# A change to a kernel

A Trainium2 kernel in raw Bass. Each change is traced through the code before it is run; then its result is given, and at the end why.

## The inputs

From the reference program:

~~~python
kernel_name = 'mk_gnn_preln_d1_gnn_r8_da53ee'
_drawn_inputs = setup_inputs
def setup_inputs(seed: int=0):
    np.random.seed(seed)
    _w = jnp.asarray
    def _rec_inputs():
        import jax
        import jax.numpy as jnp
        _gk = jax.random.key(seed)
        x = -0.000202 + 1 * jax.random.normal(jax.random.fold_in(_gk, 1), (6250, 128), jnp.float32)
        src = jax.random.randint(jax.random.fold_in(_gk, 2), (200000,), 0, 6250, jnp.int32)
        dst = jnp.minimum((6250 * jax.random.uniform(jax.random.fold_in(_gk, 3), (200000,)) ** 2.0).astype(jnp.int32), 49999)
        _o = jnp.argsort(dst, stable=True)
        src = src[_o]
        dst = dst[_o]
        return (x, src, dst)
    x, src, dst = _rec_inputs()
    def _L0_gnn_setup():
        import jax, jax.numpy as jnp
        import numpy as np
        N_NODES = 6250
        N_EDGES = 50000
        IN_DIM = 128
        HIDDEN = 128
        OUT_DIM = 128
        MIX = 4
        def _gelu(x):
            return jax.nn.gelu(x, approximate=False)
        key = jax.random.key(seed)
        ks = jax.random.split(key, 8)
        X = jax.random.normal(ks[0], (N_NODES, IN_DIM), dtype=jnp.float32)
        edge_index = jax.random.randint(ks[1], (2, N_EDGES), 0, N_NODES, dtype=jnp.int64)
        s = lambda fan_in: 1.0 / np.sqrt(fan_in)
        W1 = jax.random.uniform(ks[2], (HIDDEN, IN_DIM), jnp.float32, -s(IN_DIM), s(IN_DIM))
        b1 = jax.random.uniform(ks[3], (HIDDEN,), jnp.float32, -s(IN_DIM), s(IN_DIM))
        WA = jax.random.uniform(ks[4], (HIDDEN, HIDDEN), jnp.float32, -s(HIDDEN), s(HIDDEN))
        WB = jax.random.uniform(ks[5], (MIX, HIDDEN), jnp.float32, -s(HIDDEN), s(HIDDEN))
        W2 = jax.random.uniform(ks[6], (OUT_DIM, 2 * HIDDEN), jnp.float32, -s(2 * HIDDEN), s(2 * HIDDEN))
        b2 = jax.random.uniform(ks[7], (OUT_DIM,), jnp.float32, -s(2 * HIDDEN), s(2 * HIDDEN))
        return {'X': X, 'edge_index': edge_index, 'W1': W1, 'b1': b1, 'WA': WA, 'WB': WB, 'W2': W2, 'b2': b2}
    _L0_gnn_all = _L0_gnn_setup()
    _L0_gnn_in = {k: v for k, v in _L0_gnn_all.items() if k in ('W1', 'b1', 'WA', 'WB', 'W2', 'b2')}
    del _L0_gnn_all
    return {'x': x, 'src': src, 'dst': dst, 'L0_gnn_W1': _L0_gnn_in['W1'], 'L0_gnn_b1': _L0_gnn_in['b1'], 'L0_gnn_WA': _L0_gnn_in['WA'], 'L0_gnn_WB': _L0_gnn_in['WB'], 'L0_gnn_W2': _L0_gnn_in['W2'], 'L0_gnn_b2': _L0_gnn_in['b2']}
def setup_inputs(seed=0):
    import zlib
    import numpy as np
    out = dict(_drawn_inputs(seed))
    spreads = {}
    factors = {'L0_gnn_b1': 6.811, 'L0_gnn_WA': 8.0, 'L0_gnn_WB': 8.0}
    for name, (base, spread) in spreads.items():
        noise = np.random.default_rng([zlib.crc32(name.encode()), seed]).standard_normal(out[name].shape)
        drawn = base * np.exp(spread * noise) if base else spread * noise
        out[name] = jnp.asarray(drawn.astype(out[name].dtype))
    for name, factor in factors.items():
        out[name] = (out[name] * factor).astype(out[name].dtype)
    return out
~~~

## The kernel

This version passes the check below. Parts that the changes do not touch are left out, as marked.

~~~python
import concourse.bass as bass
from concourse import mybir
from contextlib import ExitStack
P = 128
N = 6250
E = 200000
D = 128
MIX = 4
PL = MIX + 1
SPL = 3
NT = -(-N // P)
NCH = -(-NT // 4)
EARLY = 10
AHEAD = 6
CBUFS = 3
NN = NT * P
ET = 1568
GP = 112
GC = ET // GP
PAD_DST = 1 << 20
EPS = 1e-5
RSQRT_BITS = 0x5F3759DF
EDGE = [0, 100, 400, 698, 996, 1294, 1536]
K = len(EDGE) - 1
WIDE = [EDGE[k + 1] - EDGE[k] for k in range(K)]
FROM = [0, 191, 388, 516, 617, 705]
TO = [204, 404, 528, 630, 717, 781]
GSZ = [6, 3, 2, 2, 2, 1]
CWS = [10, 10, 10, 10, 10, 8]
CW = max(CWS)
S = K - 1
LOWEST = EDGE[2]
PITCH = [max(WIDE[2::2]), LOWEST]
SW = max(WIDE[2:])
GROUPS = [(TO[k] - FROM[k]) // GSZ[k] for k in range(K)]
ORDER = list(range(K - 1, -1, -1))
TILE0 = {k: sum(TO[j] - FROM[j] for j in ORDER[:ORDER.index(k)]) for k in ORDER}
GROUP0 = {k: sum(GROUPS[j] for j in ORDER[:ORDER.index(k)]) for k in ORDER}
CTT = sum(TO[k] - FROM[k] for k in range(K))
CGG = sum(GROUPS)
EXACT = 256
GUARD = 8192.0
D0 = EDGE[K]
DT = D0 // P
G0 = 768
G1 = 1564
G = 2
W = 24
TG = G1 - G0
NG = TG // G
NA = N - D0 + W
R = 8
ROW = 140
PITCH_R = 198
TP = 2 * (D + MIX)
NP = 1 + SPL * MIX
SLOT = PL * W
EV = MIX + 2
EV_LAST = 2 * MIX
EV_BANK = [2, 4, 5, 6]
MB = 3
EB = 4
HA = 6
HB = 4
LEAD = 16
CROW = LEAD + SPL * MIX * D
CB = 4
AB = 7
NAB = NT // AB
WROWS = MIX * SPL
PRE = 30
GATHERS = [36, 68, 76, 76, 76, 66]
LOW_GROUPS = [0, 14, 13, 7, 0, 0]
assert sum(GATHERS) == NG and len(GATHERS) == S + 1 and DT * P == D0
assert sum(LOW_GROUPS) == GROUPS[0] and len(LOW_GROUPS) == S + 1
GPS = 4
U = GPS * G
STEPS = ET // U
NGG = ET // G
PASSES = -(-N // W)
NACC = N + W
MS = 3
class Count:
    def __init__(self, chunk, index, number, first):
        self.chunk = chunk
        self.index = index
        self.number = number
        self.first = first
        self.size = GSZ[chunk]
        self.key = TILE0[chunk] + GSZ[chunk] * index
class Slot:
    def __init__(self, stage, at, unit, gathers, counts):
        self.stage = stage
        self.at = at
        self.unit = unit
        self.gathers = gathers
        self.counts = counts
def share(n, q, slots):
    return range(n * q // slots, n * (q + 1) // slots) if 0 <= q < slots else range(0)
def weave(a, b):
    at = [((i + 0.5) / len(part), n, x) for n, part in enumerate((a, b)) for i, x in enumerate(part)]
    return [x for _, _, x in sorted(at)]
# ... lines 103 to 123 left out
SLOTS = schedule()
KEYS = [c.key + t for slot in SLOTS for c in slot.counts for t in range(c.size)]
BUILT = [sum(len(slot.counts) for slot in SLOTS if slot.stage < s) for s in range(S + 1)]
def half(k):
    return k % 2 if k else 1
def first_column(k):
    return EDGE[1] if k % 2 else 0
def moving(k):
    return (0, LOWEST) if k == 1 else (first_column(k), first_column(k) + WIDE[k])
def sum_columns(k):
    n = moving(k)[1] - moving(k)[0]
    banks = MIX if k == 1 else 2
    return [(m, n // banks * m, n // banks * (m + 1)) for m in range(banks)]
def gnn_kernel(nc, x, src_e, dst_e, dst_g, w1t, b1, wat, wbt, w2t, b2, out):
    f32 = mybir.dt.float32
    i32 = mybir.dt.int32
# ... lines 140 to 142 left out
    ALU = mybir.AluOpType
    ACT = mybir.ActivationFunctionType
    AX = mybir.AxisListType
    ctx = ExitStack()
    with ctx:
        def sb(name, shape, dt=f32):
            return ctx.enter_context(nc.sbuf_tensor(name, shape, dt))
        def sem(name):
            return ctx.enter_context(nc.semaphore(name))
        def dram(name, shape, dt=f32):
            return nc.dram_tensor(name, shape, dt, kind="Internal").ap()
# ... lines 154 to 162 left out
        HALF = NT * PITCH[0] // 2
        ACC0 = HALF + NT * PITCH[1] // 2
        big = sb("big", [P, ACC0 + PL * NA])
        def at(first, size):
            return big[:, first:first + size]
        counts = [at(b * HALF, NT * PITCH[b] // 2).bitcast(bf16).rearrange("p (a n) -> p a n", n=PITCH[b]) for b in (0, 1)]
# ... lines 169 to 171 left out
        QW = 3104 + R * PITCH_R + CTT + -(-CTT // 2) + HA * NT * CW // 2 + MIX * SW
# ... lines 173 to 179 left out
        KA_WORDS = -(-CTT // 2)
# ... lines 181 to 184 left out
        stage = q[:, STAGE0:STAGE0 + MIX * SW].rearrange("p (m n) -> p m n", m=MIX)
        sstage = sb("sstage", [NP, LOWEST])
        src_g = sb("src_g", [P, TG], i32)
        dloc_g = sb("dloc_g", [P, TG], bf16)
        base_g = sb("base_g", [1, NG], i16)
        base_c = sb("base_c", [1, CGG], i16)
        hot_b = sb("hot_b", [P, 2, HB, P], bf16)
        eq = sb("eq", [P, EB, G, W], bf16)
        mask = sb("mask", [P, MB, G, MIX, W])
        iota_a = sb("iota_a", [P, NT * CW], f16)
        iota_b = sb("iota_b", [P, P], bf16)
        iota = sb("iota", [P, W])
        zero = sb("zero", [P, P], bf16)
        zero_w = zero[:, 0:2].bitcast(f32)
        ones = sb("ones", [P, 1])
        edge_t = sb("edge_t", [P, 2 * K + 2])
        shifts = sb("shifts", [P, 2], i32)
        wb_sb = sb("wb_sb", [P, MIX])
        b1_sb = sb("b1_sb", [P, 1])
        most_p = sb("most_p", [P, 1 + NAB])
        smax = sb("smax", [1, K])
        marks = sb("marks", [1, 8])
        flag = sb("flag", [1, 1], i32)
        span = sb("span", [1, 1], i32)
        done = sb("done", [P, 3])
        def pro(first, size):
            return at(first, size)
        work = pro(HALF, 12 * 512).rearrange("p (k n) -> p k n", k=12)
        z = [work[:, i, :].rearrange("p (a d) -> p a d", d=D) for i in (0, 1)]
        hn = [work[:, i, :] for i in (2, 3)]
        ht = [work[:, i, :] for i in (4, 5, 6)]
        gu = [work[:, i, :] for i in (7, 8)]
        gh = [work[:, i, :] for i in (9, 10)]
        stats = work[:, 11, 0:6 * NT].rearrange("p (a s) -> p a s", s=6)
        newton = work[:, 11, 6 * NT:7 * NT]
        WORK1 = HALF + 12 * 512
        ident = pro(WORK1, P)
        w1_sb = pro(WORK1 + P, D)
# ... lines 223 to 229 left out
        TAIL = [CBUFS * 4 * MIX * D, CBUFS * 4 * CROW // 2, 2 * 4 * ROW, 32, GC * P]
# ... lines 231 to 240 left out
        EARLY_ZERO = [ACC0, TAIL0 - 2 * GC]
        LAST = range(NCH - CBUFS, NCH)
        ZEROED = 3 + 2 * CBUFS
        C3_WORDS = 4 * CROW // 2
        dst_r = q[:, 0:ET].bitcast(i32)
        tmin_b = q[:, ET:2 * ET].bitcast(i32)
        src_r = q[:, 2 * ET:2 * ET + TO[K - 1]].bitcast(i32)
        assert 2 * ET + TO[K - 1] <= KEY0
        S0 = max(TO[k] - FROM[k] for k in range(K))
        scr = [q[:, STAGE0 + S0 * i:STAGE0 + S0 * (i + 1)] for i in range(3)]
        low_g = q[:, STAGE0 + 3 * S0:STAGE0 + 3 * S0 + NG]
        assert 3 * S0 + NG <= MIX * SW
        tmin_r = q[0:1, KEY0:KEY0 + ET].bitcast(i32)
        tmax_r = q[0:1, KEY0 + ET:KEY0 + 2 * ET].bitcast(i32)
        most_r = q[0:1, KEY0 + 2 * ET:KEY0 + 2 * ET + P]
        assert KEY0 + 2 * ET + P <= STAGE0 + MIX * SW
        FR = max(CGG, NG)
        frow = [big[0:1, MIX * D0 + FR * i:MIX * D0 + FR * (i + 1)] for i in range(2)]
        assert MIX * D0 + 2 * FR <= HALF
        acc_g = at(0, PL * NACC).rearrange("p (m n) -> p m n", m=PL)
        GEN0 = PL * NACC
        src_a = at(GEN0, ET).bitcast(i32)
        dloc_a = at(GEN0 + ET, ET)
        tmin_a = at(GEN0 + 2 * ET, ET).bitcast(i32)
        low_a = at(GEN0 + 3 * ET, NGG)
        base_a = big[0:1, GEN0 + 3 * ET + NGG:GEN0 + 3 * ET + NGG + NGG // 2].bitcast(i16)
        tmax_a = q[0:1, KEY0:KEY0 + ET].bitcast(i32)
        wide_a = q[0:1, KEY0 + ET:KEY0 + ET + NGG].bitcast(i32)
        assert GEN0 + 3 * ET + NGG + NGG // 2 <= ACC0 + PL * NA
        idx = src_g[:, 0:U]
        x_own = at(HALF, NT * D).rearrange("p (a d) -> p a d", d=D)
        weights = q[0:WROWS, 0:NN // 2].bitcast(bf16)
        sums_n = q[:, NN // 2:NN // 2 + NP * NT].rearrange("p (m a) -> p m a", m=NP)
        assert NN // 2 + NP * NT <= KEY0
        res = q[:, KEY0:KEY0 + 8 * D].rearrange("p (b a d) -> p b a d", b=2, a=4)
        fa = [q[:, KEY0 + 8 * D + 4 * P * i:KEY0 + 8 * D + 4 * P * (i + 1)] for i in (0, 1)]
        E1 = KEY0 + 16 * D
        weights_n = q[:, E1:E1 + MIX * NT].rearrange("p (m a) -> p m a", m=MIX)
# ... lines 279 to 287 left out
        ps = ctx.enter_context(nc.psum_tensor("ps", [P, 8, 512], f32))
        XQ = [0, 4, 16, 32, NT]
        XP = len(XQ) - 1
# ... lines 291 to 297 left out
        consts = sem("consts")
# ... lines 299 to 349 left out
        unit_done = sem("unit_done")
# ... lines 351 to 363 left out
        moved = sem("moved")
        cleared = sem("cleared")
# ... lines 366 to 384 left out
        GBANKS = (0, 7, 1)
        def group_psum(g, c0, c1):
            first = SLOT * (g % 2)
            return ps[:, GBANKS[g // 2 % 2], first + c0:first + c1]
        block = ctx.enter_context(nc.Block())
        def tiles(c):
            return range(4 * c, min(4 * c + 4, NT))
        def cols(c):
            return slice(512 * c, 512 * c + P * len(tiles(c)))
        def x_part(c):
            return next(i for i in range(XP) if 4 * c < XQ[i + 1])
        ETILES = [(a, min(a + 4, DT)) for a in range(0, DT, 4)] + [(a, min(a + 4, NT)) for a in range(DT, NT, 4)]
        NE = len(ETILES)
        NDENSE = -(-DT // 4)
        def agg(c, m0, m1):
            a0, a1 = ETILES[c]
            if c < NDENSE:
                return dn[:, m0:m1, P * a0:P * a1]
            return acc[:, m0:m1, P * a0 - D0:P * a1 - D0]
        def general_path(eng, step):
            eng.wait_ge(general_ready, 1)
            widest = eng.value_load(span[0:1, 0:1], min_val=0, max_val=N)
            with eng.Fori(0, PASSES) as w:
                with eng.If(widest >= w * W):
                    with eng.Fori(0, STEPS) as i:
                        step(i, w * STEPS + i)
        def flagged(eng):
            eng.wait_ge(flag_ready, 1)
            return eng.value_load(flag[0:1, 0:1], min_val=0, max_val=1)
        def count_wait(k):
            if k == 0:
                return 1
            r = (K - 1 - k) // 2
            return (1 if k % 2 == (K - 1) % 2 else NAB) + NAB * r
        @block.sync
        def _(sp):
# ... lines 421 to 436 left out
            sp.wait_ge(st_bounds, 32)
            sp.dma_start(tmin_b, bounds[0:1, :].to_broadcast([P, ET])).then_inc(ld_base, 16)
            for c in range(NCH + 3):
                if c < NCH:
# ... lines 441 to 456 left out
            for u in range(S * NT):
# ... lines 458 to 461 left out
                if u >= CB:
                    sp.wait_ge(unit_done, u - CB + 1)
                sp.dma_start(cbuf[:, u % CB, :], parts[:, a, :]).then_inc(cbuf_loaded[u % CB], 16)
                if s >= 2 and a == 4:
# ... lines 466 to 469 left out
                if s == S and a == 18:
# ... lines 471 to 473 left out
                    sp.dma_start(tmax_r, bounds[1:2, :]).then_inc(rows_loaded, 16)
                    sp.wait_ge(most_ready, NAB + 1)
                    sp.dma_start(most_d.rearrange("(p a) -> p a", a=1), most_p[:, NAB:NAB + 1]).then_inc(most_stored, 16)
                if s == S and a == 24:
                    sp.wait_ge(most_stored, 16)
# ... lines 479 to 486 left out
            with sp.If(flagged(sp) >= 1):
                sp.wait_ge(unit_done, S * NT)
                sp.wait_ge(added, NG)
                sp.wait_ge(dn_loaded, 16 * (S - 1))
                sp.wait_ge(dense_stored, 32 * (S - 1) + 16)
                sp.dma_start(src_a, src_e).then_inc(ld_general, 16)
                sp.dma_start(dloc_a.bitcast(i32), dst_e).then_inc(ld_general, 16)
                sp.dma_start(tmin_a, bounds[0:1, :].to_broadcast([P, ET])).then_inc(ld_general, 16)
                sp.dma_start(tmax_a, bounds[1:2, :]).then_inc(ld_general, 16)
                sp.wait_ge(general_gelu, MIX)
                sp.dma_start(dense_d, acc_g[:, 0:MIX, 0:D0]).then_inc(general_stored, 16)
                sp.dma_start(rest_d, acc_g[:, :, D0:NACC]).then_inc(general_stored, 16)
                sp.dma_start(sums_d[:, 0:D0], acc_g[0:NP, MIX, 0:D0]).then_inc(general_stored, 16)
                sp.wait_ge(general_stored, 48)
                sp.dma_start(dn, dense_d).then_inc(general_loaded, 16)
# ... lines 502 to 505 left out
            sp.wait_ge(dense_stored, 32 * (S - 1) + 16)
            sp.dma_start(sums_d[:, D0:NN], acc[0:NP, MIX, 0:NN - D0]).then_inc(sums_stored, 16)
            sp.sem_inc(edges_done, 1)
            sp.wait_ge(sums_stored, 16)
            sp.dma_start(sums_n, sums_d.rearrange("r (p a) -> p r a", a=NT)).then_inc(sums_loaded, 16)
            sp.wait_ge(unit_done, S * NT)
            sp.wait_ge(own_stored, 16 * NCH)
            for i in range(4):
# ... lines 514 to 521 left out
            for c in range(NE):
                a0, a1 = ETILES[c]
                sp.wait_ge(res_ready, c + 1)
                sp.dma_start(out[:, a0:a1, :], res[:, c % 2, 0:a1 - a0, :]).then_inc(res_stored[c % 2], 16)
            sp.wait_ge(res_stored[0], 16 * ((NE + 1) // 2))
            sp.wait_ge(res_stored[1], 16 * (NE // 2))
        @block.gpsimd
        def _(pool):
            pool.memset(ident, 0.0).then_inc(consts, 1)
            pool.iota(iota[:, :], [[1, W]], base=0, channel_multiplier=0,
                      allow_small_or_imprecise_dtypes=True).then_inc(consts, 1)
            pool.iota(iota_a[:, :], [[1, NT * CW]], base=0, channel_multiplier=0,
                      allow_small_or_imprecise_dtypes=True).then_inc(consts, 1)
            pool.iota(iota_b[:, :], [[1, P]], base=0, channel_multiplier=0,
                      allow_small_or_imprecise_dtypes=True).then_inc(consts, 1)
            pool.wait_ge(consts, 4)
            pool.affine_select(out=ident, in_=ident, compare_op=ALU.not_equal, fill=1.0,
                               base=0, pattern=[[-1, P]], channel_multiplier=1).then_inc(consts, 1)
            pool.memset(ones[:, :], 1.0).then_inc(consts, 1)
            pool.memset(zero[:, :], 0.0).then_inc(consts, 1)
            for k in range(K + 1):
                pool.memset(edge_t[:, k:k + 1], float(EDGE[k])).then_inc(smalls, 1)
            for k in range(K):
                pool.memset(edge_t[:, K + 2 + k:K + 3 + k], float(EDGE[k + 1] - CWS[k])).then_inc(smalls, 1)
            pool.memset(edge_t[:, K + 1:K + 2], float(RSQRT_BITS)).then_inc(smalls, 1)
            pool.memset(shifts[:, 0:1], 1).then_inc(smalls, 1)
            pool.memset(shifts[:, 1:2], P.bit_length() - 1).then_inc(smalls, 1)
# ... lines 549 to 566 left out
                    def part(s):
                        return row_b[:, b % 2, 0:k, TP + 1 + MIX * s:TP + 1 + MIX * (s + 1)]
# ... lines 569 to 589 left out
            pool.wait_ge(keys_ready, 1)
            pool.memset(ring[:, :, ROW:PITCH_R], 0.0).then_inc(ring_padded, 1)
            for t in range(TG):
                if t >= R and t % G == 0:
# ... lines 594 to 599 left out
                def step(i, n):
                    for j in range(GPS):
                        pool.wait_ge(idx_ready, GPS * n + j + 1)
                        pool.nop(nofuse=True)
                        for s in range(G * j, G * j + G):
                            pool.indirect_dma_start(
                                out=ring[:, s, 0:ROW], out_offset=None, in_=table,
                                in_offset=bass.IndirectOffsetOnAxis(ap=idx[:, s:s + 1], axis=0),
                            ).then_inc(gathered[s], 16)
# ... lines 609 to 613 left out
            pool.affine_select(out=unit, in_=unit, compare_op=ALU.not_equal, fill=1.0,
                               base=0, pattern=[[-1, P]], channel_multiplier=1).then_inc(chosen, 1)
            pool.affine_select(out=choose[:, :, :], in_=choose[:, :, :], compare_op=ALU.is_ge, fill=0.0,
                               base=0, pattern=[[-SPL, MIX], [0, P]], channel_multiplier=1).then_inc(chosen, 1)
            pool.wait_ge(chosen, 4)
            pool.affine_select(out=choose[:, :, :], in_=choose[:, :, :], compare_op=ALU.is_ge, fill=0.0,
                               base=SPL - 1, pattern=[[SPL, MIX], [0, P]], channel_multiplier=-1).then_inc(chosen, 1)
            for c in range(NE):
                pool.wait_ge(prod_ready, 2 * c + 2)
                pool.tensor_tensor(agg(c, 0, 2), agg(c, 0, 2), agg(c, 2, 4), ALU.add).then_inc(pair_ready, 1)
        @block.scalar
        def _(act):
            def normalise(c):
                act.wait_ge(stats_ready, x_part(c) + 1)
                if c >= 2:
                    act.wait_ge(zt_ready, c - 1)
                for j, a in enumerate(tiles(c)):
                    last = nc.scalar.activation(z[c % 2][:, j, :], x_sb[:, a, :], ACT.Identity,
                                                scale=rstd[:, a:a + 1], bias=mv[:, a, 0:1])
                last.then_inc(z_ready, 1)
            def clear(b, a0, a1, c0=0):
                rows = at(b * HALF + a0 * PITCH[b] // 2, (a1 - a0) * PITCH[b] // 2)
                rows = rows.rearrange("p (a n) -> p a n", n=PITCH[b] // 2)[:, :, c0 // 2:]
                nc.scalar.activation(rows, zero_w[:, 0:1, None].to_broadcast([P, a1 - a0, (PITCH[b] - c0) // 2]),
                                     ACT.Copy).then_inc(counts_clear[b], 1)
            def wipe(first, size):
                nc.scalar.activation(at(first, size), zero_w[:, 0:1].to_broadcast([P, size]),
                                     ACT.Copy).then_inc(late_zeroed, 1)
            normalise(0)
            act.wait_ge(ld_w, 80)
            for c in range(NCH + 6):
# ... lines 645 to 670 left out
                    k = len(tiles(b))
                    act.wait_ge(rows_ready, b + 1)
                    if b >= 2:
                        act.wait_ge(row_stored[b % 2], 16 * (b // 2))
                        act.wait_ge(products_made, b - 1)
                    nc.scalar.activation(row[:, b % 2, 0:k, 0:D],
                                         ps[:, 4 + b % 2, 0:P * k].rearrange("p (a d) -> p a d", d=D),
                                         ACT.Copy).then_inc(h_copied, 1)
                if c == NCH + 2:
                    act.wait_ge(consts, 7)
                    act.wait_ge(own_ready, NCH)
                    act.wait_ge(b2_added, NCH)
                    act.wait_ge(stats_ready, XP)
                    clear(1, 0, NT)
                if 5 <= c < NCH + 5:
                    b = c - 5
                    k = len(tiles(b))
                    act.wait_ge(products_made, b + 1)
                    act.wait_ge(row_set, 3)
# ... lines 690 to 713 left out
            def hot_batch(b):
                n = min(HB, CTT - HB * b)
                if b >= 2:
                    act.wait_ge(counted, HB * (b - 1))
                for i in range(n):
                    t = KEYS[HB * b + i]
                    last = nc.scalar.activation(hot_b[:, b % 2, i, :], iota_b[:, :], ACT.Abs, bias=nkey_b[:, t:t + 1])
                last.then_inc(off_ready, 1)
                act.wait_ge(off_ready, b + 1)
                nc.scalar.activation(hot_b[:, b % 2, 0:n, :], hot_b[:, b % 2, 0:n, :], ACT.Relu,
                                     bias=ones[:, :], scale=-1.0).then_inc(hot_b_ready, 1)
            def evacuate(b, to):
                n = moving(b)[1] - moving(b)[0]
                for m in range(MIX):
                    nc.scalar.activation(to[:, m, 0:n], ps[:, 3 + m, 0:n], ACT.Gelu).then_inc(evacuated, 1)
                    for _, c0, c1 in sum_columns(b)[m:m + 1]:
                        nc.scalar.activation(sstage[:, c0:c1], ps[0:NP, 3 + m, n:n + c1 - c0],
                                             ACT.Copy).then_inc(evacuated, 1)
# ... lines 732 to 737 left out
            for i, slot in enumerate(SLOTS):
                s = slot.stage
                k = K - s
                if s >= 2 and slot.at == 0:
                    b = k + 1
                    act.wait_ge(unit_done, NT * (s - 1))
                    if s >= 3:
                        act.wait_ge(dense_stored, 32 * (s - 2))
# ... lines 746 to 756 left out
                if s >= 1 and k >= 3 and slot.at % AB == 2 and slot.at > AB:
                    a1 = AB * (slot.at // AB)
                    act.wait_ge(unit_done, NT * (s - 1) + a1)
                    clear(k % 2, a1 - AB, a1, first_column(k))
            act.wait_ge(unit_done, NT * S)
            act.wait_ge(dense_stored, 32 * (S - 1))
            act.wait_ge(sums_checked, S - 1)
            evacuate(1, dn)
            with act.If(flagged(act) >= 1):
                def step(i, n):
                    for j in range(GPS):
                        act.wait_ge(group_summed, GPS * n + (NG - GPS) + j + 1)
                        nc.scalar.activation(idx[:, G * j:G * j + G], src_a[:, bass.ds(U * i + G * j, G)],
                                             ACT.Copy).then_inc(idx_ready, 1)
# ... lines 771 to 773 left out
                for m in range(MIX):
                    nc.scalar.activation(acc_g[:, m, 0:D0], acc_g[:, m, 0:D0], ACT.Gelu).then_inc(general_gelu, 1)
            act.wait_ge(edges_done, 2)
            ahead = AHEAD
# ... lines 778 to 798 left out
        def _(v):
            link_count = [0]
            def link(ins):
                ins.then_inc(dve, 1)
                link_count[0] += 1
            def chained():
                v.wait_ge(dve, link_count[0])
            def moments(a0, a1):
                part = x_part(a0 // 4)
                v.wait_ge(ld_x[part], 16)
                for a in range(a0, a1):
                    link(nc.vector.bn_stats(stats[:, a, :], x_sb[:, a, :]))
                chained()
                for a in range(a0, a1):
                    link(nc.vector.bn_aggr(mv[:, a, :], stats[:, a, :]))
# ... lines 814 to 864 left out
            def gather_keys():
                link(nc.vector.tensor_reduce(low_g, tmin_b[:, G0:G1].rearrange("p (j t) -> p j t", t=G),
                                             axis=AX.X, op=ALU.min))
                chained()
                link(nc.vector.tensor_scalar_max(low_g, low_g, float(D0)))
                chained()
                link(nc.vector.tensor_tensor(dloc_g[:, :].rearrange("p (j t) -> p j t", t=G),
                                             dst_r[:, G0:G1].rearrange("p (j t) -> p j t", t=G),
                                             low_g[:, :, None].to_broadcast([P, NG, G]), ALU.subtract))
                link(nc.vector.tensor_scalar_add(base_g[:, :], low_g[0:1, :], -float(D0)))
# ... lines 875 to 930 left out
                    v.wait_ge(part_hi, b + 1)
                    v.wait_ge(t_split, b + 1)
                    nc.vector.tensor_copy(c3[:, b % CBUFS, 0:k, 0:NP],
                                          row_b[:, b % 2, 0:k, TP:TP + NP]).then_inc(t_in_parts, 1)
                    nc.vector.tensor_tensor(cf[:, b % CBUFS, 0:k, :, :], cf[:, b % CBUFS, 0:k, :, :],
                                            c3[:, b % CBUFS, 0:k, LEAD:LEAD + MIX * D]
                                            .rearrange("p a (m d) -> p a m d", m=MIX),
                                            ALU.subtract).then_inc(rest_made, 1)
            v.wait_ge(early_zeroed, 1)
            v.wait_ge(consts, 7)
            regs_g = [nc.vector.alloc_register(f"start_g{i}") for i in range(6)]
            regs_c = [nc.vector.alloc_register(f"start_c{i}") for i in range(4)]
            starts_g, starts_c = {}, {}
            def column(reg, cell, largest):
                v.load([reg], cell)
                return v.snap(reg, min_val=0, max_val=largest)
            def make_eq(g):
                if g >= EB:
                    v.wait_ge(group_summed, g - EB + 2)
                nc.vector.tensor_tensor(eq[:, g % EB:g % EB + 2, :, :].rearrange("p g t w -> p (g t) w"),
                                        iota_b[:, None, 0:W].to_broadcast([P, 2 * G, W]),
                                        dloc_g[:, G * g:G * g + 2 * G][:, :, None].to_broadcast([P, 2 * G, W]),
                                        ALU.is_equal).then_inc(eq_ready, 2)
            def make_mask(g):
                s = G * g % R
                for t in range(G):
                    v.wait_ge(gathered[s + t], 16 * (G * g // R + 1))
                if g >= MB:
                    v.wait_ge(group_summed, g - MB + 1)
                v.wait_ge(eq_ready, g + 1)
                nc.vector.tensor_tensor(mask[:, g % MB, :, :, :],
                                        eq[:, g % EB, :, None, :].to_broadcast([P, G, MIX, W]),
                                        ring[:, s:s + G, D:D + MIX][:, :, :, None].to_broadcast([P, G, MIX, W]),
                                        ALU.mult).then_inc(masks_ready, 1)
            def add_group(g):
                v.wait_ge(group_summed, min(g + 2 - g % 2, NG))
                if g == 0:
                    v.wait_ge(late_zeroed, ZEROED)
                else:
                    v.wait_ge(added, g)
                to = acc[:, :, bass.ds(starts_g.pop(g), W)]
                nc.vector.tensor_tensor(to, to, group_psum(g, 0, SLOT)
                                        .rearrange("p (m w) -> p m w", w=W), ALU.add).then_inc(added, 1)
            def add_counts(c):
                k = c.chunk
                v.wait_ge(counted, c.first + c.size)
                if c.index == 0:
                    v.wait_ge(counts_clear[half(k)], count_wait(k))
                if c.number > 0:
                    v.wait_ge(counts_added, c.number)
                w = CWS[k]
                to = counts[half(k)][:, :, first_column(k):first_column(k) + WIDE[k]]
                to = to[:, :, bass.ds(starts_c.pop(c.number), w)]
                nc.vector.tensor_tensor(to, to, ps[:, 1 + c.number % 2, 0:NT * w].rearrange("p (a w) -> p a w", w=w),
                                        ALU.add).then_inc(counts_added, 1)
            def hots(c):
                n = NT * CWS[c.chunk]
                for t in range(c.size):
                    ct = c.first + t
                    if ct >= HA:
                        v.wait_ge(counted, ct - HA + 1)
                    nc.vector.tensor_scalar(hot_a[:, ct % HA, 0:n], iota_a[:, 0:n], key_a[:, c.key + t:c.key + t + 1],
                                            None, ALU.is_equal).then_inc(hot_a_ready, 1)
            def check_bounds():
# ... lines 995 to 1029 left out
                chained()
                link(nc.vector.tensor_reduce(marks[:, 2:3], hg, axis=AX.X, op=ALU.max))
                link(nc.vector.tensor_reduce(marks[:, 3:4], tmax_r[:, 0:G0], axis=AX.X, op=ALU.max))
                link(nc.vector.tensor_reduce(marks[:, 4:5], tmin_r[:, TO[0]:ET], axis=AX.X, op=ALU.max))
                v.wait_ge(sums_checked, S - 1)
                link(nc.vector.tensor_reduce(marks[:, 5:6], smax[:, 2:K], axis=AX.X, op=ALU.max))
            make_eq(0)
            pending_g, pending_c = [], None
            for slot in SLOTS:
                s = slot.stage
                if s >= 2 and slot.at == 1:
                    b = K - s + 1
                    v.wait_ge(evacuated, EV * (s - 1))
                    nc.vector.tensor_reduce(smax[:, b:b + 1], sstage[0:1, 0:WIDE[b]], axis=AX.X, op=ALU.max)\
                        .then_inc(sums_checked, 1)
                if s == S and slot.at % 2 == 0 and slot.at // 2 < NAB:
                    i = slot.at // 2
                    v.wait_ge(counts_added, CGG)
                    nc.vector.tensor_reduce(most_p[:, i:i + 1], counts[1][:, AB * i:AB * i + AB, :], axis=AX.XY,
                                            op=ALU.max).then_inc(most_ready, 1)
                if s == S and slot.at == 2 * NAB:
                    v.wait_ge(most_ready, NAB)
                    nc.vector.tensor_reduce(most_p[:, NAB:NAB + 1], most_p[:, 0:NAB], axis=AX.X, op=ALU.max)\
                        .then_inc(most_ready, 1)
                for g in slot.gathers:
                    starts_g[g] = column(regs_g[g % 6], base_g[:, g:g + 1], N - D0)
                    if g % 2 == 1 and g + 1 < NG:
                        make_eq(g + 1)
# ... lines 1058 to 1077 left out
            v.wait_ge(most_loaded, 16)
            link(nc.vector.tensor_reduce(marks[:, 6:7], most_r, axis=AX.X, op=ALU.max))
            chained()
            for m, least in enumerate((CWS[K - 1], CW, W, 1, 1, EXACT, EXACT)):
                link(nc.vector.tensor_scalar(marks[:, m:m + 1], marks[:, m:m + 1], float(least), None, ALU.is_ge))
            chained()
            nc.vector.tensor_reduce(flag[:, :], marks[:, 0:7], axis=AX.X, op=ALU.max).then_inc(flag_ready, 1)
            with v.If(flagged(v) >= 1):
                v.wait_ge(unit_done, S * NT)
                v.wait_ge(evacuated, EV * (S - 1) + EV_LAST)
                v.wait_ge(dn_loaded, 16 * (S - 1))
                v.wait_ge(added, NG)
                nc.vector.memset(big[:, 0:PL * NACC], 0.0).then_inc(cleared, 1)
                v.wait_ge(ld_general, 64)
                nc.vector.tensor_reduce(low_a, tmin_a.rearrange("p (j t) -> p j t", t=G), axis=AX.X,
                                        op=ALU.min).then_inc(cleared, 1)
                nc.vector.tensor_reduce(wide_a, tmax_a.rearrange("p (j t) -> p j t", t=G), axis=AX.X,
                                        op=ALU.max).then_inc(cleared, 1)
                v.wait_ge(cleared, 3)
                nc.vector.tensor_tensor(dloc_a.rearrange("p (j t) -> p j t", t=G),
                                        dloc_a.bitcast(i32).rearrange("p (j t) -> p j t", t=G),
                                        low_a[:, :, None].to_broadcast([P, NGG, G]), ALU.subtract).then_inc(cleared, 1)
                nc.vector.tensor_tensor(wide_a, wide_a, low_a[0:1, :], ALU.subtract).then_inc(cleared, 1)
                nc.vector.tensor_copy(base_a, low_a[0:1, :]).then_inc(cleared, 1)
                v.wait_ge(cleared, 6)
                nc.vector.tensor_reduce(span[:, :], wide_a, axis=AX.X, op=ALU.max).then_inc(general_ready, 1)
                v.wait_ge(general_ready, 1)
                widest = v.value_load(span[0:1, 0:1], min_val=0, max_val=N)
                start_regs = [nc.vector.alloc_register(f"start_{j}") for j in range(GPS)]
                with v.Fori(0, PASSES) as w:
                    with v.If(widest >= w * W):
                        with v.Fori(0, STEPS) as i:
                            n = w * STEPS + i
                            v.load(start_regs, base_a[:, bass.ds(GPS * i, GPS)])
                            starts = [v.snap(reg, min_val=0, max_val=N) for reg in start_regs]
                            def add(j):
                                v.wait_ge(group_summed, GPS * n + NG + j + 1)
                                v.wait_ge(added, GPS * n + NG + j)
                                to = acc_g[:, :, bass.ds(starts[j], W)]
                                nc.vector.tensor_tensor(to, to, ps[:, GBANKS[j % MS], 0:SLOT]
                                                        .rearrange("p (m w) -> p m w", w=W), ALU.add)\
                                    .then_inc(added, 1)
                            for j in range(GPS):
                                nc.vector.tensor_tensor(
                                    eq[:, j % MS, :, :], iota[:, None, :].to_broadcast([P, G, W]),
                                    dloc_a[:, bass.ds(U * i + G * j, G)][:, :, None].to_broadcast([P, G, W]),
                                    ALU.is_equal).then_inc(eq_ready, 1)
# ... lines 1125 to 1129 left out
                                    mask[:, j % MS, :, :, :],
                                    eq[:, j % MS, :, None, :].to_broadcast([P, G, MIX, W]),
                                    ring[:, G * j:G * j + G, D:D + MIX][:, :, :, None].to_broadcast([P, G, MIX, W]),
                                    ALU.mult).then_inc(masks_ready, 1)
                                if j >= MS - 1:
                                    add(j - MS + 1)
                            for j in range(GPS - MS + 1, GPS):
                                add(j)
                        nc.vector.tensor_scalar(base_a, base_a, float(W), float(N), ALU.add, ALU.min).then_inc(moved, 1)
                        nc.vector.tensor_scalar_add(iota[:, :], iota[:, :], float(W)).then_inc(moved, 1)
                        v.wait_ge(moved, 2 * w + 2)
                        v.nop(nofuse=True)
                nc.vector.memset(done[:, 1:2], 0.0).then_inc(general_summed, 1)
            nc.vector.memset(done[:, 2:3], 0.0).then_inc(edges_done, 1)
            v.wait_ge(sums_loaded, 16)
            count = sums_n[:, 0, :]
            link(nc.vector.tensor_scalar_max(count, count, 1.0))
            link(nc.vector.tensor_tensor(sums_n[:, 1:5, :], sums_n[:, 1:5, :], sums_n[:, 5:9, :], ALU.add))
            chained()
# ... lines 1149 to 1170 left out
                        pair = agg(c, 2 * h, 2 * h + 2)
                        nc.vector.tensor_tensor(pair, pair, ps[:, 2 * (t % 3):2 * (t % 3) + 2, 0:k], ALU.mult)\
                            .then_inc(prod_ready, 1)
                if c >= 1:
                    v.wait_ge(pair_ready, c)
                    nc.vector.tensor_tensor(agg(c - 1, 0, 1), agg(c - 1, 0, 1), agg(c - 1, 1, 2),
                                            ALU.add).then_inc(node_ready, 1)
        @block.tensor
        def _(pe):
            pe.wait_ge(consts, 7)
            pe.wait_ge(ld_w, 80)
            for c in range(NCH + 3):
                if c < NCH:
                    pe.wait_ge(z_ready, c + 1)
                    if c >= 2:
                        pe.wait_ge(hn_ready, c - 1)
                    for j in range(len(tiles(c))):
                        last = nc.tensor.transpose(ps[:, c % 2, P * j:P * j + P], z[c % 2][:, j, :], ident)
                    last.then_inc(zt_ready, 1)
                if 1 <= c < NCH + 1:
# ... lines 1191 to 1193 left out
                    if b >= 1:
                        pe.wait_ge(ht_ready, b)
                    nc.tensor.matmul(ps[:, 2, 0:k], w1_sb, hn[b % 2][:, 0:k], start=True, stop=True)\
                        .then_inc(h_ready, 1)
                if 2 <= c < NCH + 2:
# ... lines 1199 to 1235 left out
            def sum_group(o, b, e, s):
                for t in range(G):
                    nc.tensor.matmul(o[:, 0:MIX * W], ring[:, s + t, 0:D], mask[:, b, t, :, :],
                                     start=(t == 0), stop=(t == G - 1))
                for t in range(G):
                    last = nc.tensor.matmul(o[:, MIX * W:SLOT], ring_b[:, s + t, TP:TP + P],
                                            eq[:, e, t, :], start=(t == 0), stop=(t == G - 1))
                last.then_inc(group_summed, 1)
            def fill(bank):
                nc.tensor.matmul(ps[:, 3 + bank, :], zero[:, :], zero[:, None, :].to_broadcast([P, 4, P]),
                                 start=True, stop=True)
            for slot in SLOTS:
# ... lines 1248 to 1268 left out
                if s >= 1:
# ... lines 1270 to 1278 left out
                    for m in range(MIX):
                        if a == 0 and s >= 2:
                            pe.wait_ge(evacuated, EV * (s - 2) + EV_BANK[m])
                        for part in range(SPL):
# ... lines 1283 to 1285 left out
                            if m in sums and part == 0:
                                d0, d1 = sums[m]
                                nc.tensor.matmul(ps[:, 3 + m, n:n + d1 - d0], c[:, 0:P],
                                                 counts[k % 2][:, a, c0 + d0:c0 + d1], start=False, stop=False)
                    last.then_inc(unit_done, 1)
            with pe.If(flagged(pe) >= 1):
                def step(i, n):
                    for j in range(GPS):
                        pe.wait_ge(masks_ready, GPS * n + NG + j + 1)
                        sum_group(ps[:, GBANKS[j % MS], 0:SLOT], j % MS, j % MS, G * j)
# ... lines 1296 to 1325 left out
_OUT = "out_dram"
def kernel(x, src, dst, L0_gnn_W1, L0_gnn_b1, L0_gnn_WA, L0_gnn_WB, L0_gnn_W2, L0_gnn_b2):
# ... lines 1328 to 1331 left out
    def by_partition(a):
        return _np.ascontiguousarray(a.reshape(-1, P, *a.shape[1:]).swapaxes(0, 1))
# ... lines 1334 to 1350 left out
    for name, a in laid_out.items():
        arrays[f"in_{name}"] = a = _np.ascontiguousarray(a)
        args.append(nc.dram_tensor(f"in_{name}", a.shape, _mybir.dt.from_np(a.dtype), kind="ExternalInput").ap())
    out = nc.dram_tensor(_OUT, (P, NT, D), _mybir.dt.float32, kind="ExternalOutput").ap()
# ... lines 1355 to 1358 left out
~~~

## The check

Each version is built for the chip and then run in the instruction-level simulator with its race detector on. The run must end, and the outputs must be finite and agree with the reference within bounds. A version can fail by a data race, a semaphore race, a deadlock, NaN or inf, wrong values, a read of memory that it has not written, or a refusal by the build. The simulator fills memory that was never written with NaN and refuses most reads of bytes that still belong to an earlier tile.

## Change 1, to the kernel above

~~~diff
--- before.py
+++ after.py
@@ -58,7 +58,7 @@
 EV = MIX + 2
 EV_LAST = 2 * MIX
 EV_BANK = [2, 4, 5, 6]
-MB = 3
+MB = 4
 EB = 4
 HA = 6
 HB = 4
~~~

### Trace

1. The diff has one hunk: `MB = 3` becomes `MB = 4`. Printed uses of `MB` are the tensor `mask = sb("mask", [P, MB, G, MIX, W])`, the index `g % MB` in `make_mask`, and its wait `group_summed, g - MB + 1`. No PSUM bank, semaphore name or DRAM tensor changes. The tensor engine's call of `sum_group(o, b, e, s)` in the slot loop is left out, so its `b` is not seen.

2. Vector side, can a mask slot be overwritten while still being read? For g = 0..3 no slot wait applies; slots 0, 1, 2, 3 are fresh. At g = 4 the slot is 0 and the wait is `group_summed >= 1`, so group 0 is finished. At g = 200 the slot is 0, the wait is 197, and the former user, group 196, is the 197th. At g = 397 the slot is 1, the wait is 394, and group 393 is the 394th. The increment rides on the last matmul of `sum_group`, and matmuls complete in program order, so both mask matmuls are over. The reuse distance closes.

3. Did the old, stricter wait protect anything else? `make_eq(g)` has its own wait, `group_summed >= g - EB + 2`. For the pair written at g = 4, slots 0 and 1, the wait is 2: groups 0 and 1 are done. The ring is protected on the Pool queue, in lines left out, and not by this wait. `add_group` waits on `group_summed` up to `min(g + 2 - g % 2, NG)` itself. Nothing printed leans on the removed slack.

4. The general path indexes `mask[:, j % MS]` with `MS = 3`, on both engines. A four-deep tensor still contains slots 0 to 2. It begins after `added >= NG`, hence after all 398 groups are summed. Shapes and engine operands are unchanged: the mask write stays an SBUF vector multiply and the matmul reads the same `[P, MIX, W]` slice.

5. Space: one mask slot is 2·4·24 = 192 fp32 words, 768 bytes per partition. The large tensors need adding. `PITCH = [298, 400]`, `HALF = 49·149 = 7301`, `ACC0 = 7301 + 9800 = 17101`, `NA = 4738`; `big` is 17101 + 23690 = 40791 words, 163164 bytes. `CTT = 204+213+140+114+100+76 = 847`; `QW = 3104+1584+847+424+1470+1192 = 8621` words, 34484 bytes (its allocation line is left out; the width is printed). Running sum 197648.

6. Next: `sstage` 1600, `src_g` 3184, `dloc_g` 1592, `base_g` 796, `base_c` 358·2 = 716, `hot_b` 2048, `eq` 384: sum 207968. Old `mask` 2304 gives 210272. `iota_a` 980, `iota_b` 256, `iota` 96, `zero` 256 give 211860. The small ones, `ones` 4, `edge_t` 56, `shifts` 8, `wb_sb` 16, `b1_sb` 4, `most_p` 32, `smax` 24, `marks` 32, `flag` 4, `span` 4, `done` 12, give 212056.

7. The Trainium skill, on the SBUF page, leaves about 208 KiB per partition once the 16 KiB descriptor scratch is taken from 224 KiB: 212992 bytes. Before the change 936 bytes are free. Afterwards the raw sum is 212824, with 168 left. Does rounding of tensor starts consume 168? With 32-byte rounding the eleven small tensors waste 188 bytes, and `big`, `q`, `src_g`, `dloc_g`, `base_g`, `base_c` and `iota_a` waste 4+12+16+8+4+20+12 = 76. That is 212320 before, fitting with 672 free, and 213088 after, 96 over. Any constant column that the builder holds for activation biases narrows it further. The Trainium skill does not say how raw tensors are rounded, so this is likely rather than proved.

8. Weighing: synchronisation closes at every printed point, with the slot reuse closed by `v.wait_ge(group_summed, g - MB + 1)`. The exposed place is allocation: 768 bytes go into a partition with at most 936 free, and ordinary rounding pushes it past 212992. A build refusal for space would come before any run. The forecast is a refusal, with a real chance that packing without rounding fits and the version passes.

Verdict before the run: the build refuses it (chance of passing: 37 in 100).

### Result

The version was refused by the build.

~~~text
AssertionError: ran out of SBUF while allocating tensor wb_sb (dt.float32[128, 4]); need 16B, have 24B (base=229320, top=229344)
  line 1355, in kernel: gnn_kernel(nc, *args, out)
  line 202, in gnn_kernel: wb_sb = sb("wb_sb", [P, MIX])
  line 149, in sb: return ctx.enter_context(nc.sbuf_tensor(name, shape, dt))
~~~

## Trying a fix

Step 7 found it: `MB = 4` adds 768 bytes and rounding exhausts SBUF. From base 229320, the next 32-byte start is top 229344, so `wb_sb`'s 16 bytes fail despite the 24. Through `done` 236 bytes are missing; `iota_b`, 256 bytes, duplicates the start of `iota_a`.

~~~diff
--- before.py
+++ after.py
@@ -193,5 +193,5 @@
         mask = sb("mask", [P, MB, G, MIX, W])
         iota_a = sb("iota_a", [P, NT * CW], f16)
-        iota_b = sb("iota_b", [P, P], bf16)
+        iota_b = iota_a[:, 0:P]
         iota = sb("iota", [P, W])
         zero = sb("zero", [P, P], bf16)
@@ -532,7 +532,5 @@
                       allow_small_or_imprecise_dtypes=True).then_inc(consts, 1)
             pool.iota(iota_a[:, :], [[1, NT * CW]], base=0, channel_multiplier=0,
-                      allow_small_or_imprecise_dtypes=True).then_inc(consts, 1)
-            pool.iota(iota_b[:, :], [[1, P]], base=0, channel_multiplier=0,
-                      allow_small_or_imprecise_dtypes=True).then_inc(consts, 1)
+                      allow_small_or_imprecise_dtypes=True).then_inc(consts, 2)
             pool.wait_ge(consts, 4)
             pool.affine_select(out=ident, in_=ident, compare_op=ALU.not_equal, fill=1.0,
~~~

The view frees 256 bytes, so `done` ends at 229324, 20 below the top. Both types hold 0 to 127 exactly, and the increment of 2 keeps the waits for 4 and 7 on `consts` complete. The risks are a left-out use that needs `iota_b` as bf16, a left-out allocation after `done`, and an operation that refuses mixed f16 and bf16 inputs. None appears in the printed lines, so a pass is more likely. Chance of passing: 80 in 100.

The patched version passed the check.

The run confirms that the space now suffices and that f16 and bf16 inputs mix here; the patched version was not run on a chip. It cures the shortage and keeps `MB = 4`, giving up only the separate bf16 `iota_b`. The forecast's risks did not show. At most 20 bytes stay free, so a further tensor would not fit.

## Why change 1 failed

The deciding rule comes from the message: 16 bytes are refused with 24 left, from which the 32-byte rounding of starts is inferred. The rounded printed shapes end at 212808 after `shifts`. The base therefore implies 16512 bytes below them: the skill's 16 KiB scratch plus 128 bytes that no printed line explains. Usable space is 229344 − 16512 = 212832 bytes. The passing kernel needs 212320 rounded, so 512 spare bytes protected it.

On a chip. The build refuses this version, so no program exists and nothing reaches a chip.

The trace in hindsight. The forecast was right, by the right cause: step 7 decided it, with the raw sum and the 32-byte rounding.

Step 7's limit is false: "212992 bytes" should be 212832, as the message's base and top imply. So "936 bytes are free" is 776 and "168 left" is 8. "672 free" is 512 and "96 over" is 256 with the last size rounded as well, or 236 to the last byte of `done`.

The sums of steps 5 and 6 recount exactly. The result supports the rounding left as "likely rather than proved". The slot-reuse steps rest on `group_summed` alone. The unseen `b` of `sum_group` stayed open there; the patched version keeps `MB = 4` and passed the race detector.

To carry over. When a change deepens a buffer in a nearly full SBUF, add every tensor in allocation order with each start rounded to 32 bytes, and treat the 208 KiB figure as approximate: here 160 bytes less were usable.
